# Re-timing the per-batch schedule: projection, second norm, gating, scatter and output store moved later; normalisation, transposes and first Q/K products moved earlier

A Trainium2 kernel in raw Bass, reviewed for correctness before it was run.

## The reference

~~~python
import numpy as np
import jax
import jax.numpy as jnp
def _softmax(x, axis=-1):
    return jax.nn.softmax(x, axis=axis)
def _gelu(x):
    return jax.nn.gelu(x, approximate=True)
def _silu(x):
    return jax.nn.silu(x)
def _sigmoid(x):
    return jax.nn.sigmoid(x)
def _layernorm(x, axis=-1, eps=1e-05):
    m = jnp.mean(x, axis=axis, keepdims=True)
    v = jnp.var(x, axis=axis, keepdims=True)
    return (x - m) / jnp.sqrt(v + eps)
def _scatter_add(tgt, idx, src, axis=0):
    return tgt.at[idx].add(src)
def _segment_sum(src, seg, n):
    return jax.ops.segment_sum(src, seg, n)
kernel_name = 'mk_audio_tower_d1_tok_audfeat1024_r4_675259'
def setup_inputs(seed: int=0):
    np.random.seed(seed)
    _w = jnp.asarray
    def _rec_inputs():
        import jax
        import jax.numpy as jnp
        _rk = jax.random.key(seed)
        x = -0.000124254 + 0.999853 * jax.random.normal(jax.random.fold_in(_rk, 1), (8, 750, 256), jnp.float32)
        return x
    x = _rec_inputs()
    def _L0_tok_setup():
        import jax, jax.numpy as jnp
        import numpy as np
        CONTEXT = (-3, 0, 3)
        SUBSAMPLING = 1
        FEAT_DIM = 256
        OUT_DIM = 256
        key = jax.random.key(seed)
        k1, k2, k3 = jax.random.split(key, 3)
        mb, t = (32, 250)
        x = jax.random.normal(k1, (mb, t, FEAT_DIM), dtype=jnp.float32)
        in_dim = FEAT_DIM * len(CONTEXT)
        scale = 1.0 / np.sqrt(in_dim)
        W = jax.random.uniform(k2, (OUT_DIM, in_dim), dtype=jnp.float32, minval=-scale, maxval=scale)
        b = jax.random.uniform(k3, (OUT_DIM,), dtype=jnp.float32, minval=-scale, maxval=scale)
        return {'input': x, 'W': W, 'b': b}
    _L0_tok_all = _L0_tok_setup()
    _L0_tok_in = {k: v for k, v in _L0_tok_all.items() if k in ('W', 'b')}
    del _L0_tok_all
    def _L0_attn_setup():
        import math
        import jax, jax.numpy as jnp
        import numpy as np
        N_EMBD = 256
        N_HEAD = 16
        key = jax.random.key(seed)
        ks = jax.random.split(key, 6)
        C = N_EMBD
        scale = 1.0 / math.sqrt(C)
        x = jax.random.normal(ks[0], (2, 512, C), dtype=jnp.float32)
        Wk = jax.random.normal(ks[1], (C, C), dtype=jnp.float32) * scale
        Wq = jax.random.normal(ks[2], (C, C), dtype=jnp.float32) * scale
        Wv = jax.random.normal(ks[3], (C, C), dtype=jnp.float32) * scale
        Wp = jax.random.normal(ks[4], (C, C), dtype=jnp.float32) * scale
        bp = jax.random.normal(ks[5], (C,), dtype=jnp.float32) * scale
        return {'x': x, 'Wk': Wk, 'Wq': Wq, 'Wv': Wv, 'Wp': Wp, 'bp': bp}
    _L0_attn_all = _L0_attn_setup()
    _L0_attn_in = {k: v for k, v in _L0_attn_all.items() if k in ('Wk', 'Wq', 'Wv', 'Wp', 'bp')}
    del _L0_attn_all
    def _L0_ffn_setup():
        import jax, jax.numpy as jnp
        import numpy as np
        B, S, D, H, E, K = (4, 512, 256, 1024, 4, 2)
        key = jax.random.key(seed)
        ks = jax.random.split(key, 7)
        s1 = 1.0 / np.sqrt(D)
        s2 = 1.0 / np.sqrt(H)
        return {'x': jax.random.normal(ks[0], (B, S, D), jnp.float32), 'w1': jax.random.uniform(ks[1], (E, D, H), jnp.float32, -s1, s1), 'b1': jax.random.uniform(ks[2], (E, H), jnp.float32, -s1, s1), 'w2': jax.random.uniform(ks[3], (E, H, D), jnp.float32, -s2, s2), 'b2': jax.random.uniform(ks[4], (E, D), jnp.float32, -s2, s2), 'wr': jax.random.uniform(ks[5], (D, E), jnp.float32, -s1, s1), 'br': jax.random.uniform(ks[6], (E,), jnp.float32, -s1, s1)}
    _L0_ffn_all = _L0_ffn_setup()
    _L0_ffn_in = {k: v for k, v in _L0_ffn_all.items() if k in ('w1', 'b1', 'w2', 'b2', 'wr', 'br')}
    del _L0_ffn_all
    return {'x': x, 'L0_tok_W': _L0_tok_in['W'], 'L0_tok_b': _L0_tok_in['b'], 'L0_attn_Wk': _L0_attn_in['Wk'], 'L0_attn_Wq': _L0_attn_in['Wq'], 'L0_attn_Wv': _L0_attn_in['Wv'], 'L0_attn_Wp': _L0_attn_in['Wp'], 'L0_attn_bp': _L0_attn_in['bp'], 'L0_ffn_w1': _L0_ffn_in['w1'], 'L0_ffn_b1': _L0_ffn_in['b1'], 'L0_ffn_w2': _L0_ffn_in['w2'], 'L0_ffn_b2': _L0_ffn_in['b2'], 'L0_ffn_wr': _L0_ffn_in['wr'], 'L0_ffn_br': _L0_ffn_in['br']}
def reference(x, L0_tok_W, L0_tok_b, L0_attn_Wk, L0_attn_Wq, L0_attn_Wv, L0_attn_Wp, L0_attn_bp, L0_ffn_w1, L0_ffn_b1, L0_ffn_w2, L0_ffn_b2, L0_ffn_wr, L0_ffn_br):
    import jax
    import jax.numpy as jnp
    def _L0_tok_ref(input, W, b):
        import jax, jax.numpy as jnp
        import numpy as np
        CONTEXT = (-3, 0, 3)
        SUBSAMPLING = 1
        FEAT_DIM = 256
        OUT_DIM = 256
        mb, t, d = input.shape
        offsets = [c - CONTEXT[0] for c in CONTEXT]
        width = CONTEXT[-1] - CONTEXT[0]
        t_out = (t - width - 1) // SUBSAMPLING + 1
        x = jnp.concatenate([input[:, o:o + (t_out - 1) * SUBSAMPLING + 1:SUBSAMPLING, :] for o in offsets], axis=-1)
        return jnp.einsum('btd,od->bto', x, W) + b
    def _L0_attn_ref(x, Wk, Wq, Wv, Wp, bp):
        import math
        import jax, jax.numpy as jnp
        import numpy as np
        N_EMBD = 256
        N_HEAD = 16
        B, T, C = x.shape
        H = N_HEAD
        D = C // H
        def heads(W):
            return (x @ W.T).reshape(B, T, H, D).transpose(0, 2, 1, 3)
        k = heads(Wk)
        q = heads(Wq)
        v = heads(Wv)
        att = jnp.einsum('bhqd,bhkd->bhqk', q, k) / math.sqrt(D)
        causal = jnp.tril(jnp.ones((T, T), dtype=bool))
        att = jnp.where(causal, att, -jnp.inf)
        att = jax.nn.softmax(att, axis=-1)
        y = jnp.einsum('bhqk,bhkd->bhqd', att, v)
        y = y.transpose(0, 2, 1, 3).reshape(B, T, C)
        return y @ Wp.T + bp
    def _L0_ffn_ref(x, w1, b1, w2, b2, wr, br):
        import jax, jax.numpy as jnp
        import numpy as np
        B, S, D, H, E, K = (4, 512, 256, 1024, 4, 2)
        Bx, Sx, Dx = x.shape
        xf = x.reshape(-1, Dx)
        logits = xf @ wr + br
        topk_vals, topk_idx = jax.lax.top_k(logits, K)
        gates = jax.nn.softmax(topk_vals, axis=-1)
        h = jax.nn.gelu(jnp.einsum('nd,edh->enh', xf, w1) + b1[:, None, :], approximate=False)
        y = jnp.einsum('enh,ehd->end', h, w2) + b2[:, None, :]
        c = jnp.einsum('eh,ehd->ed', jax.nn.gelu(b1, approximate=False), w2) + b2
        c_sum = c.sum(axis=0)
        yt = jnp.transpose(y, (1, 0, 2))
        y_sel = jnp.take_along_axis(yt, topk_idx[:, :, None], axis=1)
        c_sel = c[topk_idx]
        out = jnp.einsum('nk,nkd->nd', gates, y_sel - c_sel + c_sum[None, None, :])
        return out.reshape(Bx, Sx, Dx)
    h = _L0_tok_ref(x, L0_tok_W, L0_tok_b)
    h = h + _L0_attn_ref(_layernorm(h, axis=-1), L0_attn_Wk, L0_attn_Wq, L0_attn_Wv, L0_attn_Wp, L0_attn_bp)
    h = h + _L0_ffn_ref(_layernorm(h, axis=-1), L0_ffn_w1, L0_ffn_b1, L0_ffn_w2, L0_ffn_b2, L0_ffn_wr, L0_ffn_br)
    return h
_drawn_inputs = setup_inputs
def setup_inputs(seed=0):
    import zlib
    import numpy as np
    out = dict(_drawn_inputs(seed))
    spreads = {}
    factors = {}
    for name, (base, spread) in spreads.items():
        noise = np.random.default_rng([zlib.crc32(name.encode()), seed]).standard_normal(out[name].shape)
        drawn = base * np.exp(spread * noise) if base else spread * noise
        out[name] = jnp.asarray(drawn.astype(out[name].dtype))
    for name, factor in factors.items():
        out[name] = (out[name] * factor).astype(out[name].dtype)
    return out
~~~

## The kernel before

This version passed the check below.

Parts that the change does not touch are left out, as marked.

~~~python
import numpy as np
import concourse.bass as bass
import concourse.mybir as mybir
from contextlib import ExitStack
fp32, fp32r, bf16 = mybir.dt.float32, mybir.dt.float32r, mybir.dt.bfloat16
i32, u32 = mybir.dt.int32, mybir.dt.uint32
ALU = mybir.AluOpType
ACT = mybir.ActivationFunctionType
AX = mybir.AxisListType
NB, T_IN, D = 8, 750, 256
SHIFTS = (0, 3, 6)
T = T_IN - SHIFTS[-1]
NT = 6
TT = T // NT
HALF = T // 2
NH, DH = 16, 16
NG, HG = 4, 4
KC = D // 128
EPS = 1e-5
NEG = -1.0e30
NE, TOP, H = 4, 2, 1024
NM = H // 128
DA = D + NE
XW = D + 8
CAP = NB * T + 384
BIG = 1 << 20
GATE_STEPS, PLACE_STEPS = 15, 11
assert TT * NT == T and TT <= 128 and HALF <= 512
NPART = 3
K_PARTS = (0, 1, 2, 0, 1, 0)
Q_PARTS = (2, 1, 0, 1, 0, 0)
assert sorted(zip(K_PARTS, Q_PARTS)) == [(k, q) for k in range(NPART) for q in range(NPART) if k + q < NPART]
ROWS = DH * len(K_PARTS)
HM = 128 // DH
MX = ([(5, h, 1, s * HALF, HALF) for h in range(HG) for s in range(2)]
      + [(4, h, 1, s * 310, 310) for h in range(HG) for s in range(2)]
      + [(i, h, 1, 0, (i + 1) * TT) for i in (3, 2) for h in range(HG)]
      + [(1, h, 2, 0, 2 * TT) for h in (0, 2)]
      + [(0, 0, 4, 0, TT)])
ST = ([[(0, h, s * HALF, HALF)] for h in range(HG) for s in range(2)]
      + [[(1, h, TT + s * 310, 310)] for h in range(HG) for s in range(2)]
      + [[(2, h, 2 * TT, 4 * TT)] for h in range(HG)]
      + [[(3, h, 3 * TT, 3 * TT), (5, h, 5 * TT, TT)] for h in range(HG)]
      + [[(4, h, 4 * TT, 2 * TT), (4, h + 1, 4 * TT, 2 * TT)] for h in (0, 2)])
NMX, NST = len(MX), len(ST)
MXB, STB, PAB = 2, 2, 2
assert (NG * NMX) % MXB == 0 and (NG * NST) % STB == 0
PV_ORDER = (0, 1, 2, 3, 5, 4)
PV_AFTER = (8, 16, 20, 24, 24, 26)
LEAD = 12
PV_LAG = 4
PB = 3
def part_at(n, t):
    return t if n // 2 % 2 == 0 else NPART - 1 - t
def later(value):
    return not isinstance(value, int) or value > 0
def mx_events(first, last):
    for u in range(first, last):
        yield "mx", u
        g, k = divmod(u, NMX)
        if g and k in (1, 3, 4):
            yield {1: "mx_row", 3: "mx_turn", 4: "mx_neg"}[k], g - 1
def front_events():
    yield "x_load", 0
    for p in range(2 * KC):
        yield "x", p
    for i in range(NT):
        yield "tok", i
    yield "x_load", 1
    yield "norm", 0
    for i in range(NT):
        yield "xn", i
    for n in range(4):
        yield "turn", n
    for p in range(3):
        yield "bias", p
    yield "h1_store", 0
    for m in range(KC):
        for n in range(4):
            yield "qk", 4 * m + n
        yield "load_stack", 2 * m
        yield "load_stack", 2 * m + 1
    yield from mx_events(0, NMX + LEAD)
def pv_events(g):
    for o in range(NT):
        yield NST * g + PV_AFTER[o] + PV_LAG, ("pv", (g, o))
    yield NST * (g + 1) + PV_LAG + 1, ("pv_copy", g)
def body_events(first, last):
    beside = {}
    def put(s, *event):
        beside.setdefault(s, []).append(event)
    for g in range(-1 if not first else 0, NG):
        for s, event in pv_events(g):
            if 0 <= s < NG * NST:
                put(s, *event)
    for i in range(NT):
        put(5 + i, "v", i)
        if not last:
            put(11 + 2 * i, "tok", i)
        if not first:
            put(23 + 2 * i, "proj", i)
    if not first:
        put(6, "fold", -1)
        put(10, "recip", -1)
        put(11, "spread_out", -1)
        put(14, "spread_in", -1)
        put(1, "scale", -2)
        put(20, "scale", -1)
        put(4, "late_stack", 2)
        put(19, "late_stack", NG - 1)
        put(36, "norm2", 0)
        for i, s in enumerate((39, 40, 42, 43, 45, 46)):
            put(s, "scale2", i)
        put(42, "h2_store", 0)
        for p, s in enumerate((48, 49, 51, 52)):
            put(s, "gate", p)
        put(54, "count", 0)
        put(55, "place", 0)
        put(56, "place", 1)
        for i, s in enumerate((58, 61, 64, 67, 71, 74, 78, 81, 84, 88, 91, 95)):
            put(s, "scatter", i)
    for g, s in ((0, 45), (1, 60), (2, 86)):
        put(s, "fold", g)
    put(73, "recip", 0)
    put(75, "spread_out", 0)
    put(79, "spread_in", 0)
    for n, (load, split, store) in enumerate(((2, 10, 13), (19, 26, 29), (47, 57, 62), (67, 76, 98))):
        put(load, "wload", n)
        put(split, "wsplit", n)
        put(store, "wstore", n)
    if not first:
        put(7, "res_load", -1)
    if last:
        put(73, "res_load", 0)
    if not last:
        for p in range(2 * KC):
            put(2 + 2 * p, "x", p)
        put(22, "norm", 0)
        for i in range(NT):
            put(24 + 2 * i, "xn", i)
        for n, s in enumerate((30, 32, 35, 36)):
            put(s, "turn", n)
        for p, s in enumerate((35, 36, 37)):
            put(s, "bias", p)
        put(53, "h1_store", 0)
        for n in range(4):
            put(38 + 3 * n, "qk", n)
            put(59 + 3 * n, "qk", n + 4)
        put(51, "load_stack", 0)
        put(72, "load_stack", 1)
        put(35, "x_load", 1)
    else:
        for s, kind in ((68, "mx_row"), (70, "mx_turn"), (72, "mx_neg")):
            put(s, kind, NG - 1)
        for m, s in enumerate(W2_SLOT):
            put(s, "w2_load", m)
    mx_at = NMX + LEAD
    mx_end = NG * NMX if last else NG * NMX + NMX + LEAD
    for s in range(NG * NST):
        want = min(NMX + LEAD + (s + 1) * NMX // NST, mx_end)
        g, k = divmod(s, NST)
        yield "st", s
        yield from mx_events(mx_at, want)
        mx_at = max(mx_at, want)
        for o in range(NT):
            if PV_AFTER[o] == k + 1:
                yield "mask", (g, o)
        yield from beside.get(s, ())
def bank_in_turn(events):
    held, turning = [], False
    for e in events:
        if turning and e[0] in ("v", "proj", "tok", "turn", "qk", "h1_store", "load_stack", "h2_store",
                                  "norm2", "scale2", "gate", "count", "place", "scatter"):
            held.append(e)
            continue
        yield e
        if e[0] == "mx_turn":
            turning = True
        if e[0] == "mx_neg":
            turning = False
            yield from held
            held = []
def tail_events():
    for s, event in sorted(pv_events(-1)):
        if s >= 0:
            yield event
    yield "fold", -1
    yield "prelude", 0
    yield "scale", -2
    for kind in ("recip", "spread_out", "spread_in", "scale"):
        yield kind, -1
    for i in range(NT):
        yield "proj", i
    yield "h2_store", 0
    yield "norm2", 0
    for i in range(NT):
        yield "scale2", i
    for p in range(4):
        yield "gate", p
    yield "count", 0
    yield "gelu", 0
    for p in range(2):
        yield "place", p
    yield "table", 0
    for i in range(TOP * NT):
        yield "scatter", i
HOLDERS = ("tok", "turn", "qk", "v", "proj", "count", "mx_turn")
def bank_table():
    table, used = {}, [0]
    def emit(events, b, a):
        for kind, n in events:
            if kind in HOLDERS:
                table[kind, b, a, n] = used[0] % PAB
                used[0] += 1
    over_batches(None, emit)
    return table
def over_batches(eng, emit):
    emit(front_events(), 0, 0)
    for b in range(NB):
        emit(bank_in_turn(body_events(b == 0, b == NB - 1)), b, b + 1)
    emit(tail_events(), NB, NB + 1)
TILE, TB = 384, 3
NTL = (TOP * NB * T + NE * (TILE - 1)) // TILE
NCH = NE * NM
BEHIND = 2
W1RUN = 2048
L1B, HFB, HPB, XGB = 4, 4, 4, 3
KMAX = -(-NB * T // TILE)
W2_SLOT = (46, 50, 54, 58, 76, 80, 96, 100)
def expert_events():
    yield "const", 0
    yield "const", 1
    yield "turn", (0, 0)
    yield "turn", (0, 1)
    for t in range(NTL):
        for s in range(NM):
            yield "l1", t * NM + s
            if t and s < BEHIND:
                yield "l2", t * NM + s - BEHIND
                if s == BEHIND - 1:
                    yield "y", t - 1
            if s >= BEHIND:
                yield "l2", t * NM + s - BEHIND
            if s == 0:
                yield "offset", t
                if t:
                    yield "offs", t - 1
            if t + 1 < NTL and s in (3, 5):
                yield "turn", (t + 1, s // 2 - 1)
    yield "offs", NTL - 1
    for s in range(BEHIND):
        yield "l2", NTL * NM + s - BEHIND
    yield "y", NTL - 1
def layer(nc, xT, tokWT, tokW, tokb, wkT, wqT, wvT, wpT, wp, bp, bcols, wr, br, wall, h1_s, qk_s, r_s, out, ws, xs, b1T, b2, base):
    with ExitStack() as es:
        memory = ExitStack()
        def sb(name, shape, dt=fp32):
            return memory.enter_context(nc.sbuf_tensor(name, shape, dt))
        def ps(name, shape):
            return memory.enter_context(nc.psum_tensor(name, shape, fp32))
        def keep(name, shape, dt=fp32):
            return es.enter_context(nc.sbuf_tensor(name, shape, dt))
        def keep_bank(name, shape):
            return es.enter_context(nc.psum_tensor(name, shape, fp32))
        tokw = [sb(f"tokw{p}", [128, 3 * KC, DA], fp32r) for p in range(2)]
        qkvw = [sb(f"qkvw{p}", [128, 3 * KC, D], fp32r) for p in range(2)]
        xraw = sb("xraw", [128, KC, T_IN])
        xp = [sb(f"xp{p}", [128, KC, T_IN], fp32r) for p in range(2)]
        xn = sb("xn", [TT, NT, D])
        xnT = [sb(f"xnT{p}", [128, KC, T], fp32r) for p in range(2)]
        h1 = sb("h1", [TT, NT, DA])
        parts = sb("parts", [128, PB, NPART, HALF], bf16)
        rest = sb("rest", [128, 2, HALF])
        tokb_row = sb("tokb_row", [TT, DA])
        wraw = sb("wraw", [128, 512])
        whi = sb("whi", [128, 512], fp32r)
        wlo = sb("wlo", [128, 512], fp32r)
        kst, qst = [], []
        for g in range(NG):
            kst.append(sb(f"kst{g}", [ROWS + NPART, HG, T], bf16))
            qst.append(sb(f"qst{g}", [ROWS + NPART, HG, T], bf16))
        projw = sb("projw", [128, KC, DA])
        bp_row = sb("bp_row", [TT, DA])
        ident = sb("ident", [128, 128])
        mask_row = sb("mask_row", [TT, T], bf16)
        unused = sb("unused", [TT, 2, 4 * TT], bf16)
        power = sb("power", [TT, NT])
        stats = sb("stats", [TT, NT, 6])
        mv = sb("mv", [TT, NT, 2])
        veps = sb("veps", [TT, NT])
        rstd = sb("rstd", [TT, NT])
        vaug = sb("vaug", [TT, NT, NH, DH + 1])
        mxp = sb("mxp", [TT, 2, HG * NT, 2])
        mxg = sb("mxg", [TT, HG * NT])
        negr = sb("negr", [HG * NT, TT])
        negp = sb("negp", [HG * NT, NPART, TT], bf16)
        prob = {0: sb("prob0", [128, HG, T]), 1: sb("prob1", [128, HG, T - TT]),
                2: sb("prob2", [TT, HG, 4 * TT]), 4: sb("prob4", [TT, HG, 2 * TT])}
        prob35 = sb("prob35", [TT, HG, 4 * TT])
        spare = sb("spare", [128, 4 * T])
        yT = spare[:, 0:2 * T].rearrange("p (c t) -> p c t", c=2)
        praw = spare[:, 2 * T:4 * T].rearrange("p (c t) -> p c t", c=2)
        sums = sb("sums", [2 * HG * NT, TT])
        invs = sb("invs", [2 * HG * NT, TT])
        invb = sb("invb", [128, T])
        res = sb("res", [TT, NT, DA])
        wr_sb = sb("wr_sb", [128, KC, NE])
        bcol = sb("bcol", [128, KC, 2])
        wr_sum = sb("wr_sum", [TT, NE])
        br_row = sb("br_row", [TT, NE])
        earlier = sb("earlier", [TT, TT], bf16)
        every = sb("every", [TT, TT], bf16)
        ones = sb("ones", [128, TT])
        before = sb("before", [TT, NE, NE])
        restart = sb("restart", [TT, NE, NT])
        xrow = sb("xrow", [TT, NT, XW])
        stats2 = sb("stats2", [TT, NT, 6])
        mv2 = sb("mv2", [TT, NT, 2])
        veps2 = sb("veps2", [TT, NT])
        rstd2 = sb("rstd2", [TT, NT])
        logit = sb("logit", [TT, NT, NE])
        above = sb("above", [TT, NT, NE, NE])
        level = sb("level", [TT, NT, NE, NE])
        rank = sb("rank", [TT, NT, NE])
        chosen = sb("chosen", [TT, NE, NT])
        upto = sb("upto", [TT, NE, NT])
        rowsum = sb("rowsum", [TT, NE], bf16)
        picked = sb("picked", [TT, NT, NE])
        spot = [sb(f"spot{k}", [TT, NT, NE]) for k in range(TOP)]
        total = sb("total", [TT, NT])
        margin = sb("margin", [TT, NT, NE])
        tanh = sb("tanh", [TT, NT, NE])
        pre = sb("pre", [TT, NE])
        place = sb("place", [TT, TOP, NT], i32)
        mxb = [ps(f"mxb{i}", [128, 512]) for i in range(MXB)]
        stb = [ps(f"stb{i}", [128, 512]) for i in range(STB)]
        pvb = ps("pvb", [128, 2, 512])
        pabs = [ps(f"pab{i}", [128, 512]) for i in range(PAB)]
        pab = pabs[0]
        bank_at = bank_table()
        memory.close()
        w2p = [keep(f"w2p{p}", [128, NE, NM, D], fp32r) for p in range(2)]
        w1s = [keep("w1s0", [128, 2, KC, H], fp32r)]
        yo = keep("yo", [128, 2, TB, D])
        b1c = keep("b1c", [128, NCH])
        gb1 = keep("gb1", [128, NCH])
        gb1p = [keep(f"gb1p{p}", [128, NCH], fp32r) for p in range(2)]
        b2row = keep("b2row", [128, NE, D])
        crow = keep("crow", [128, NE, D])
# ... lines 350 to 379 left out
        def sem(name):
            return es.enter_context(nc.semaphore(name))
# ... lines 382 to 421 left out
        TABLE_STEPS = 15
# ... lines 423 to 432 left out
        def _(sp):
            sp.dma_start(tok_stage[:, :, 0:D], tokWT.rearrange("(c p) d -> p c d", p=128)).then_inc(w_loaded, 16)
            for n, w in enumerate((wkT, wqT, wvT)):
                sp.dma_start(qkv_stage[:, KC * n:KC * n + KC, :], w.rearrange("(c p) d -> p c d", p=128)).then_inc(w_loaded, 16)
            sp.dma_start(tokb_row[:, 0:D], tokb.partition_broadcast(TT)).then_inc(rows_loaded, 16)
# ... lines 438 to 444 left out
            def emit(events, b, a):
                for kind, n in events:
                    if kind == "qk":
                        sp.wait_ge(qk_low, a * 8 + n + 1)
                        sp.dma_start(qk_s[a, n // 2 % 2, n // 4, :, :, :, n % 2 * HALF:(n % 2 + 1) * HALF]
                                     .rearrange("t r h c -> (r h) t c"),
                                     parts[:, (a * 8 + n) % PB, :, :]).then_inc(parts_stored[(a * 8 + n) % PB], 16)
                    if kind in ("load_stack", "late_stack"):
                        to = a if kind == "load_stack" else b
                        for i in range(PB):
                            sp.wait_ge(parts_stored[i], 16 * ((to * 8 + n // 2 * 4 + 3 - i) // PB + 1))
# ... lines 456 to 520 left out
        def _(pool):
# ... lines 522 to 548 left out
            def emit(events, b, a):
                for kind, n in events:
# ... lines 551 to 565 left out
                    if kind == "bias":
# ... lines 567 to 570 left out
                        pool.tensor_tensor(h1[:, 2 * n:2 * n + 2, :], h1[:, 2 * n:2 * n + 2, :],
                                           bp_row[:, :].unsqueeze(1).broadcast_to([TT, 2, DA]), ALU.add).then_inc(h1_bias, 1)
                    if kind == "norm2":
                        pool.wait_ge(veps2_ready, b)
                        pool.tensor_tensor(rstd2[:, :], veps2[:, :], power[:, :], ALU.pow).then_inc(rstd2_ready, 1)
                    if kind == "scatter":
# ... lines 577 to 580 left out
                        pool.indirect_dma_start(
                            out=xs, out_offset=bass.IndirectOffsetOnAxis(ap=place[:, k, i:i + 1].bitcast(u32), axis=0),
                            in_=xrow[:, i, :], in_offset=None, bounds_check=NE * CAP - 1).then_inc(scattered, 16)
                    if kind == "mask":
# ... lines 585 to 596 left out
                    if kind == "wsplit":
# ... lines 598 to 602 left out
                        pool.tensor_tensor(wlo[:, :], wraw[:, :], whi[:, :].bitcast(fp32), ALU.subtract).then_inc(wlo_ready, 1)
                    if kind == "qk":
                        pool.wait_ge(qk_evac, a * 8 + n + 1)
                        pool.tensor_copy(parts[:, (a * 8 + n) % PB, part_at(n, 1), :], rest[:, n % 2, :]).then_inc(qk_mid, 1)
# ... lines 607 to 631 left out
        def _(act):
# ... lines 633 to 637 left out
            def emit(events, b, a):
                for kind, n in events:
                    held, at = {"place": ("count", 0), "mx_neg": ("mx_turn", n)}.get(kind, (kind, n))
                    if held in HOLDERS:
                        pab = pabs[bank_at[held, b, a, at]]
# ... lines 643 to 666 left out
                    if kind == "res_load":
# ... lines 668 to 673 left out
                        act.dma_start(res[:, :, :], h1_s[at].rearrange("(i p) d -> p i d", p=TT)).then_inc(res_loaded, 16)
                    if kind == "h2_store":
                        act.wait_ge(proj_evac, b * NT)
                        act.dma_start(out[b - 1].rearrange("(i p) d -> p i d", p=TT), res[:, :, 0:D]).then_inc(h2_stored, 16)
# ... lines 678 to 681 left out
                    if kind == "wstore":
                        act.wait_ge(wlo_ready, b * 4 + n + 1)
                        for w, half in enumerate((whi, wlo)):
                            act.dma_start(ws[b, :, w, 512 * n:512 * n + 512], half[:, :].bitcast(fp32)).then_inc(wsplit_stored, 16)
                    if kind == "pv_copy":
# ... lines 687 to 698 left out
                    if kind == "turn":
                        act.wait_ge(turn_full, a * 4 + n + 1)
                        c, half = n % 2, n // 2
                        act.activation(xnT[0][:, c, half * HALF:(half + 1) * HALF], pab[:, 0:HALF], ACT.Copy).then_inc(turn_top, 1)
                    if kind == "qk":
                        act.wait_ge(qk_full, a * 8 + n + 1)
                        if a * 8 + n >= PB:
                            act.wait_ge(parts_stored[(a * 8 + n) % PB], 16 * ((a * 8 + n) // PB))
                        act.activation(parts[:, (a * 8 + n) % PB, part_at(n, 0), :], pab[:, 0:HALF], ACT.Copy).then_inc(qk_top, 1)
                    if kind == "count":
                        act.wait_ge(gate_step, (b - 1) * GATE_STEPS + 13)
                        if later(b - 1):
# ... lines 711 to 720 left out
        def _(dve):
# ... lines 722 to 737 left out
            def emit(events, b, a):
                for kind, n in events:
                    held, at = {"place": ("count", 0), "mx_neg": ("mx_turn", n)}.get(kind, (kind, n))
                    if held in HOLDERS:
                        pab = pabs[bank_at[held, b, a, at]]
                    if kind == "tok":
# ... lines 744 to 749 left out
                        if n == NT - 1:
# ... lines 751 to 754 left out
                            dve.tensor_scalar(veps[:, :], mv[:, :, 1], EPS, None, ALU.add).then_inc(veps_ready, 1)
                    if kind == "xn":
                        if n == 0:
                            dve.wait_ge(rstd_ready, a + 1)
                            if later(a):
                                dve.wait_ge(turn_full, a * 4)
                        dve.tensor_scalar(xn[:, n, :], h1[:, n, 0:D], mv[:, n, 0:1], rstd[:, n:n + 1],
                                          ALU.subtract, ALU.mult).then_inc(xn_ready, 1)
                    if kind == "turn":
                        dve.wait_ge(turn_top, a * 4 + n + 1)
                        c, half = n % 2, n // 2
                        dve.tensor_tensor(xnT[1][:, c, half * HALF:(half + 1) * HALF], pab[:, 0:HALF],
                                          xnT[0][:, c, half * HALF:(half + 1) * HALF].bitcast(fp32),
                                          ALU.subtract).then_inc(turn_evac, 1)
                    if kind == "qk":
                        dve.wait_ge(qk_top, a * 8 + n + 1)
                        if later(a * 8 + n - 1):
# ... lines 772 to 807 left out
                    if kind == "recip":
# ... lines 809 to 812 left out
                        dve.reciprocal(invs[:, :], sums[:, :]).then_inc(inv_ready, 1)
                    if kind == "proj":
                        dve.wait_ge(proj_full, b * NT + (n + 1 - NT))
                        if n == 0:
# ... lines 817 to 819 left out
                        dve.bn_stats(stats2[:, n, :], res[:, n, 0:D]).then_inc(bn2_done, 1)
                    if kind == "norm2":
                        dve.wait_ge(bn2_done, b * NT)
                        for i in range(NT):
# ... lines 824 to 833 left out
                    if kind == "gate":
# ... lines 835 to 867 left out
                        if n == 3:
# ... lines 869 to 874 left out
                            dve.tensor_tensor_scan(upto[:, :, :].rearrange("p e i -> p (e i)"), restart[:, :, :].rearrange("p e i -> p (e i)"),
                                                   chosen[:, :, :].rearrange("p e i -> p (e i)"), 0.0, ALU.mult, ALU.add
                                                   ).then_inc(gate_step, 1)
                    if kind == "place":
                        g = (b - 1) * PLACE_STEPS
                        small = [TT, NT, NE]
# ... lines 881 to 891 left out
                        if n == 1:
# ... lines 893 to 896 left out
                            for k in range(TOP):
                                with nc.allow_low_precision(reason="whole numbers below 2**24"):
                                    dve.tensor_reduce(place[:, k, :], spot[k][:, :, :], AX.X, ALU.add).then_inc(place_step, 1)
                            dve.wait_ge(tanh_ready, b)
                            dve.tensor_scalar(tanh[:, :, :], tanh[:, :, :], 0.5, 0.5, ALU.mult, ALU.add).then_inc(place_step, 1)
# ... lines 902 to 940 left out
        def _(pe):
# ... lines 942 to 967 left out
            def split_product(out, lhs, rhs):
                steps = [(c, x, w) for c in range(len(lhs[0])) for x, w in ((0, 0), (0, 1), (1, 0))]
                for n, (c, x, w) in enumerate(steps):
                    done = nc.tensor.matmul(out, lhs[x][c], rhs[w][c], start=(n == 0), stop=(n == len(steps) - 1))
                return done
            def emit(events, b, a):
                for kind, n in events:
                    held, at = {"place": ("count", 0), "mx_neg": ("mx_turn", n)}.get(kind, (kind, n))
                    if held in HOLDERS:
                        pab = pabs[bank_at[held, b, a, at]]
# ... lines 978 to 984 left out
                    if kind == "turn":
# ... lines 986 to 988 left out
                        for i in range(3):
                            done = nc.tensor.transpose(pab[:, TT * i:TT * i + TT], xn[:, 3 * half + i, 128 * c:128 * c + 128],
                                                       ident[0:TT, 0:TT])
                        done.then_inc(turn_full, 1)
                    if kind == "qk":
                        m, which, half = n // 4, n // 2 % 2, n % 2
                        pe.wait_ge(turn_evac, a * 4 + 2 * half + 2)
# ... lines 996 to 1000 left out
                    if kind == "v":
                        pe.wait_ge(turn_evac, b * 4 + 4)
                        take_bank(pab, v_evac, b * NT + n + 1)
                        split_product(pab[0:TT, 0:D],
                                      [[xnT[p][:, c, TT * n:TT * n + TT] for c in range(KC)] for p in range(2)],
                                      [[qkvw[p][:, 2 * KC + c, :] for c in range(KC)] for p in range(2)]).then_inc(v_full, 1)
                    if kind == "proj":
                        if n == 0:
                            pe.wait_ge(scaled, 2 * b)
# ... lines 1010 to 1013 left out
                        done.then_inc(proj_full, 1)
                    if kind == "count":
                        pe.wait_ge(gate_step, (b - 1) * GATE_STEPS + 14)
                        take_bank(pab, place_step, (b - 1) * PLACE_STEPS + 2)
# ... lines 1018 to 1087 left out
        def _(pool):
            rows_out = out.rearrange("b t d -> (b t) d")
            pool.wait_ge(h2_stored, NB * 16)
            for t in range(NTL):
                pool.wait_ge(xg_loaded[t % XGB], 16 * (t // XGB + 1))
                if t:
                    pool.wait_ge(out_stored, t * TB * 16)
                for i, ids in enumerate(row_ids(t)):
                    pool.indirect_dma_start(out=acc[:, i, :], out_offset=None, in_=rows_out,
                                            in_offset=bass.IndirectOffsetOnAxis(ap=ids, axis=0),
                                            bounds_check=NB * T - 1, oob_is_err=False).then_inc(acc_loaded[i], 16)
                for i in range(TB):
                    pool.wait_ge(acc_loaded[i], (t + 1) * 16)
                    pool.wait_ge(y_evac, t * TB + i + 1)
                    pool.tensor_tensor(acc[:, i, :], acc[:, i, :], yo[:, t % 2, i, :], ALU.add).then_inc(acc_added, 1)
                for i, ids in enumerate(row_ids(t)):
                    pool.wait_ge(acc_added, t * TB + i + 1)
                    pool.indirect_dma_start(out=rows_out, out_offset=bass.IndirectOffsetOnAxis(ap=ids, axis=0),
# ... lines 1106 to 1188 left out
        def _(pe):
            pe.wait_ge(table_step, TABLE_STEPS)
            owners = {}
            for kind, n in expert_events():
# ... lines 1193 to 1219 left out
                if kind == "l1":
# ... lines 1221 to 1227 left out
                    passes = [(c, x, w) for c in range(KC) for w, x in ((0, 0), (0, 1), (1, 0))]
                    for k, (c, x, w) in enumerate(passes):
                        done = nc.tensor.matmul(l1b[n % L1B][:, 0:TILE], w1s[t % 2][:, w, c, 128 * m:128 * m + 128],
                                                x2T[x][:, t % 2, c, :], start=(k == 0), stop=(k == len(passes) - 1))
# ... lines 1232 to 1247 left out
def program(nc, x, tok_WT, tok_W, tok_b, WkT, WqT, WvT, WpT, Wp, bp, bcols, wr, br, wall, b1T, b2, out):
    h1_s = nc.dram_tensor("h1_s", [NB, T, DA], fp32, kind="Internal").ap()
    r_s = nc.dram_tensor("r_s", [2 * HG * NT, TT], fp32, kind="Internal").ap()
    qk_s = nc.dram_tensor("qk_s", [NB, 2, KC, NPART, DH, HM, T], bf16, kind="Internal").ap()
    ws = nc.dram_tensor("ws", [2 * NE, 128, 2, KC * H], fp32, kind="Internal").ap()
    xs = nc.dram_tensor("xs", [NE * CAP, XW], fp32, kind="Internal").ap()
    with ExitStack() as es:
        base = es.enter_context(nc.sbuf_tensor("base", [TT, NE], fp32))
        layer(nc, x, tok_WT, tok_W, tok_b, WkT, WqT, WvT, WpT, Wp, bp, bcols, wr, br, wall,
              h1_s, qk_s, r_s, out, ws, xs, b1T, b2, base)
def kernel(x, L0_tok_W, L0_tok_b, L0_attn_Wk, L0_attn_Wq, L0_attn_Wv, L0_attn_Wp, L0_attn_bp,
# ... lines 1259 to 1274 left out
    args = [nc.dram_tensor(name, a.shape, mybir.dt.from_np(a.dtype), kind="ExternalInput").ap()
            for name, a in arrays.items()]
    out = nc.dram_tensor("out", (NB, T, D), fp32, kind="ExternalOutput").ap()
# ... lines 1278 to 1280 left out
~~~

## The change

The change redistributes work over the 104 score slots of each batch body. The next batch's normalise, transpose, bias and first four Q/K products move up, so that the first stack load can go out at slot 48 instead of 51. The previous batch's output projection moves to slots 37 to 47, and its second norm, gating, placement and row scatter follow at 50 to 101. The store of its residual rows, which nothing needs soon, goes to slot 84, away from the busy middle of the body.

~~~diff
--- before.py
+++ after.py
@@ -97,9 +97,9 @@
         put(5 + i, "v", i)
         if not last:
             put(11 + 2 * i, "tok", i)
         if not first:
-            put(23 + 2 * i, "proj", i)
+            put(37 + 2 * i, "proj", i)
     if not first:
         put(6, "fold", -1)
         put(10, "recip", -1)
         put(11, "spread_out", -1)
@@ -107,18 +107,18 @@
         put(1, "scale", -2)
         put(20, "scale", -1)
         put(4, "late_stack", 2)
         put(19, "late_stack", NG - 1)
-        put(36, "norm2", 0)
-        for i, s in enumerate((39, 40, 42, 43, 45, 46)):
+        put(50, "norm2", 0)
+        for i, s in enumerate((52, 53, 55, 56, 58, 59)):
             put(s, "scale2", i)
-        put(42, "h2_store", 0)
-        for p, s in enumerate((48, 49, 51, 52)):
+        put(84, "h2_store", 0)
+        for p, s in enumerate((60, 61, 63, 64)):
             put(s, "gate", p)
-        put(54, "count", 0)
-        put(55, "place", 0)
-        put(56, "place", 1)
-        for i, s in enumerate((58, 61, 64, 67, 71, 74, 78, 81, 84, 88, 91, 95)):
+        put(65, "count", 0)
+        put(66, "place", 0)
+        put(67, "place", 1)
+        for i, s in enumerate((70, 73, 75, 78, 81, 84, 87, 89, 92, 95, 98, 101)):
             put(s, "scatter", i)
     for g, s in ((0, 45), (1, 60), (2, 86)):
         put(s, "fold", g)
     put(73, "recip", 0)
@@ -136,18 +136,18 @@
         for p in range(2 * KC):
             put(2 + 2 * p, "x", p)
         put(22, "norm", 0)
         for i in range(NT):
-            put(24 + 2 * i, "xn", i)
-        for n, s in enumerate((30, 32, 35, 36)):
+            put(24 + i, "xn", i)
+        for n, s in enumerate((27, 28, 30, 31)):
             put(s, "turn", n)
-        for p, s in enumerate((35, 36, 37)):
+        for p, s in enumerate((29, 30, 31)):
             put(s, "bias", p)
         put(53, "h1_store", 0)
         for n in range(4):
-            put(38 + 3 * n, "qk", n)
+            put(33 + 3 * n, "qk", n)
             put(59 + 3 * n, "qk", n + 4)
-        put(51, "load_stack", 0)
+        put(48, "load_stack", 0)
         put(72, "load_stack", 1)
         put(35, "x_load", 1)
     else:
         for s, kind in ((68, "mx_row"), (70, "mx_turn"), (72, "mx_neg")):
~~~

## The check

The check is the build for the chip, then a run in the instruction-level simulator with its race detector on. The run must end, and the outputs must be finite and agree with the reference within bounds. The ways it can end:

A. it passes
B. a data race: two accesses to the same memory (SBUF, PSUM or DRAM) that nothing orders, a PSUM bank conflict among them
C. a semaphore race: a wait that different increments can meet, or an increment or clear that is not ordered with a wait and can change what the wait sees
D. deadlock or hang: instructions wait on each other for ever, whether the build finds the cycle, the simulator stops, or the run times out
E. NaN or inf turns up in an output or on the way
F. wrong values: finite, but they differ from the reference by more than the check allows
G. a read of memory that was never written or still holds another tile's data, or an access out of bounds
H. the build refuses the kernel: no space, an operand or instruction that the hardware rules do not allow, or a check of the builder such as low-precision accumulation
I. the chip stops the program with an error

## The review, before the run

All engines walk one event list, so moving an event moves it in every queue. Cross-engine waits survive a move if the producing event stays earlier in the list, or if its queue can still reach it. The slot range is 4·26 = 104, so the last scatter at 101 still fires.

**Normalise, transpose, bias.** `xn` i is at 24+i and `turn` at 27, 28, 30, 31. Turns 0 and 1 read `xn` 0–2 (done by 26), and turns 2 and 3 read `xn` 3–5 (done by 29). `bias` p at 29–31 rewrites `h1` blocks 2p and 2p+1, whose `xn` readers sit at 29 or earlier. Bias 0 shares slot 29 with `xn` 5, which is inserted first. Safe.

**Q/K and stacks.** `qk` 0–3 are at 33, 36, 39, 42, after turn 3 at 31. `load_stack` 0 at 48 waits on `parts_stored`, whose stores SP issues by 42. Group 0's score products end at slot 25, so its stacks are free. Safe.

**PSUM rotation.** `bank_table()` is recomputed from the same list. `count` at 65 now has `qk` 6 in its slot and `place` at 66 and 67. The `qk` takes the other bank. `qk` 7 at 68 returns to the count bank behind `take_bank(pab, place_step, ...)`, and DVE runs both `place` events earlier. `proj` interleaved with `qk` at 37–47 alternates banks in the same way. Safe.

**Attention output.** `proj` reads `yT` until 47 while `fold` 0 stays at 45. If fold writes `yT`, it likely already waits on projection progress: the earlier `pv_copy` at 31 never covered projections ending at 33. PE can reach slot 47 without anything later in the queue that issues the fold: score 47 needs only the exp of slot 45, which precedes the fold. A stall, not a cycle.

**Gate, place, scatter.** `gate` 60–64, `count` 65, `place` 66–67 and `scatter` 70–101 keep their order. The next body's `scale2` starts at 52, well after.

**Residual buffer `res`, the least trusted place.** It is a single buffer. ACT issues both its refill (`res_load`, `act.dma_start(res[:, :, :], h1_s[at]...)`) and its store (`h2_store`, `act.dma_start(out[b - 1]..., res[:, :, 0:D])`). In ordinary bodies the refill at slot 7 follows the previous body's store at 84, which is fine.

The last body has a second refill that did not move: `if last: put(73, "res_load", 0)`. It loads batch 7's rows for the tail. The store of batch 6's rows, `put(84, "h2_store", 0)`, is under `if not first`, so it also runs in that body. It used to be at 42, ahead of 73, and is now behind it. `bank_in_turn` can only delay `h2_store`, and it does not hold `res_load`.

The refill's waits are not shown. It overwrites bytes that the store's DMA reads, and the Trainium skill's page "DMA: Bandwidth & Descriptors" says that sharing a queue does not order two DMAs. The version that passed the race detector therefore likely has a wait on `h2_stored`.

Bodies 1 to 6 give 6·16 = 96 increments, and the seventh store in body 7 gives 112. A refill with at = 7 needs 112. When ACT reaches slot 73 the semaphore can reach only 96, because the seventh store sits later in ACT's own in-order queue. ACT waits for ever. PE then stops for want of freed score banks, and the other queues follow.

If that wait were missing or too small, batch 6's rows would be overwritten before being stored, giving a race or wrong output. A pass would need the refill to be harmless, and it is not.

**Build, numerics, NaN.** No shape, operand or arithmetic changed. The `w2p` overlay in the last body covers front-end tiles (`tokw` to part of `h1`), which the delayed projection and gating do not use.

Chances: A 4%, B 5%, C 1%, D 85%, E 0.5%, F 3%, G 1%, H 0.3%, I 0.2%.

Forecast: D

## The result

The version deadlocked.

~~~text
DeadlockException: Deadlock detected!
simulate(): machine quiescent with 42 timeline(s) still parked — deadlock:
  core 0 I-10042: parked on SemWait { wait: SyncWait { sync_type: semaphore, id: 147, ant_name: Some("folded0"), wait_mode: sem_ge_imm, wait_value: Some(1280), wait_reg: None }, receive_overhead_ns: 11 }
  core 0 I-17473: parked on DeviceAcquire { device: Engine { engine: PE, component: WAIT_STAGE }, role: OTHER, parts: DeviceParts { mask: 65535, mode: 0 } }
  core 0 I-17473: parked on SemWait { wait: SyncWait { sync_type: semaphore, id: 140, ant_name: Some("exp_done"), wait_mode: sem_ge_imm, wait_value: Some(803), wait_reg: None }, receive_overhead_ns: 29 }
  core 0 I-17474: parked on DeviceAcquire { device: Engine { engine: PE, component: WAIT_STAGE }, role: OTHER, parts: DeviceParts { mask: 65535, mode: 0 } }
  core 0 I-17476: parked on DeviceAcquire { device: Engine { engine: PE, component: WAIT_STAGE }, role: OTHER, parts: DeviceParts { mask: 65535, mode: 0 } }
  core 0 I-17477: parked on DeviceAcquire { device: Engine { engine: PE, component: WAIT_STAGE }, role: OTHER, parts: DeviceParts { mask: 65535, mode: 0 } }
  core 0 I-17478: parked on DeviceAcquire { device: Engine { engine: PE, component: WAIT_STAGE }, role: OTHER, parts: DeviceParts { mask: 65535, mode: 0 } }
  core 0 I-17479: parked on DeviceAcquire { device: Engine { engine: PE, component: WAIT_STAGE }, role: OTHER, parts: DeviceParts { mask: 65535, mode: 0 } }
  core 0 I-17480: parked on DeviceAcquire { device: Engine { engine: PE, component: WAIT_STAGE }, role: OTHER, parts: DeviceParts { mask: 65535, mode: 0 } }
  core 0 I-17481: parked on DeviceAcquire { device: Engine { engine: PE, component: WAIT_STAGE }, role: OTHER, parts: DeviceParts { mask: 65535, mode: 0 } }
  core 0 I-17483: parked on DeviceAcquire { device: Engine { engine: PE, component: ISSUE_QUEUE }, role: OTHER, parts: DeviceParts { mask: 65535, mode: 0 } }
  core 0 I-2326: parked on SemWait { wait: SyncWait { sync_type: semaphore, id: 140, ant_name: Some("exp_done"), wait_mode: sem_ge_imm, wait_value: Some(804), wait_reg: None }, receive_overhead_ns: 35 }
  core 0 I-2328: parked on DeviceAcquire { device: Engine { engine: Pool, component: WAIT_STAGE }, role: OTHER, parts: DeviceParts { mask: 65535, mode: 0 } }
  core 0 I-2330: parked on DeviceAcquire { device: Engine { engine: Pool, component: WAIT_STAGE }, role: OTHER, parts: DeviceParts { mask: 65535, mode: 0 } }
[cut]
~~~

## The repair

A later version passed the same check. Against the failing version:

~~~diff
--- before.py
+++ after.py
@@ -105,27 +105,27 @@
         put(11, "spread_out", -1)
         put(14, "spread_in", -1)
         put(1, "scale", -2)
         put(20, "scale", -1)
         put(4, "late_stack", 2)
         put(19, "late_stack", NG - 1)
         put(50, "norm2", 0)
         for i, s in enumerate((52, 53, 55, 56, 58, 59)):
             put(s, "scale2", i)
-        put(84, "h2_store", 0)
+        put(60 if last else 84, "h2_store", 0)
         for p, s in enumerate((60, 61, 63, 64)):
             put(s, "gate", p)
         put(65, "count", 0)
         put(66, "place", 0)
         put(67, "place", 1)
         for i, s in enumerate((70, 73, 75, 78, 81, 84, 87, 89, 92, 95, 98, 101)):
             put(s, "scatter", i)
-    for g, s in ((0, 45), (1, 60), (2, 86)):
+    for g, s in ((0, 50), (1, 60), (2, 86)):
         put(s, "fold", g)
     put(73, "recip", 0)
     put(75, "spread_out", 0)
     put(79, "spread_in", 0)
     for n, (load, split, store) in enumerate(((2, 10, 13), (19, 26, 29), (47, 57, 62), (67, 76, 98))):
         put(load, "wload", n)
         put(split, "wsplit", n)
         put(store, "wstore", n)
     if not first:
~~~

## Which parts matter

Each of these was run through the same check:

- only the part of the repair at lines 114 to 114 (from `put(84, "h2_store", 0)`) of the failing version: passed the check
- only the part of the repair at lines 122 to 122 (from `for g, s in ((0, 45), (1, 60), (2, 86)):`) of the failing version: deadlocked, as before

## Why

The fault is the order of two events in the last body (b = 7). Both are ACT DMAs on the single buffer `res`.

**Code order.** In the last body the refill `put(73, "res_load", 0)`, under `if last:`, comes first on ACT. It fetches batch 7's rows for the tail. The store of batch 6's rows is `put(84, "h2_store", 0)`, under `if not first:`. It comes eleven slots later on the same in-order queue. Before the change the store was at 42, ahead of the refill.

**Who waits.** The refill overwrites bytes that the store has still to read, so it likely waits for `h2_stored`. That wait is in lines left out and is inferred here.
- `pool.wait_ge(h2_stored, NB * 16)` shows 16 per store.
- Bodies 1 to 6 give 96, and the refill needs the seventh store, so 112.
- That store stands behind the refill in ACT's own queue, so ACT waits for itself.

Bodies 1 to 6 are spared. Their only refill is at slot 7, ahead of their own store; in bodies 2 to 6 it needs the store of the body before, and in body 1 no store has been made yet.

**The message.** With one `exp_done` per score unit (inferred), seven bodies give 7·104 = 728.
- PE waits for 803. Two score banks mean that unit s of the last body waits for the exp of unit s−2, a count of 728 + s − 1. So s = 76, and the missing exp is unit 74's. Unit 75 got past 802, so the count stands at exactly 802.
- A parked instruction for which no engine is printed, listed just before parked Pool ones, waits for 804 = 728 + 52 + 24. That fits the `mask` events of group 2 after slot 75.
- So the exp of unit 73 finished and that of unit 74 did not. If ACT takes each exp at its unit's slot (those lines are left out), the refill lies between them.

**The repair.** `put(60 if last else 84, "h2_store", 0)` puts the last body's store ahead of its refill and after the last `proj` at slot 47. Applied alone, this line passed. It is a cure: the order is again one that can be met, and nothing in the repair removes a wait. Ordinary bodies keep slot 84.

Moving `fold` 0 from 45 to 50 is not part of the cure. Applied alone it deadlocked as before, and the store's line passed without it. What it gains is not shown.

**Not settled.** The list is cut after part of its 42 parked timelines, and no `h2_stored` wait is in what is printed. The wait on `folded0` for 1280, which is 80 increments of 16, is not accounted for. Its engine, its place and the DMAs per `fold` are in lines left out. The part runs show that moving the store ends the deadlock, so this wait does not need the `fold` line changed.

## On a chip

It would hang on a chip too: ACT's queue is in order, and the increment it waits for comes from a DMA that the same queue issues later. This rests on the code, on the inferred wait and on the Trainium skill's page "Debugging Trainium Hangs", which names unsatisfiable semaphore waits as a cause of hangs; no chip run is shown.

## The review in hindsight

The review named the fault, its place and the letter. The deciding step was to look for a second event on `res` that had not moved: "The last body has a second refill that did not move". It then noted that `put(84, "h2_store", 0)` also runs in that body, and compared 73 with 84 on one queue.

It inferred the hidden wait from the fact that the earlier version passed the race detector, and said that the wait was not shown. Its prediction that PE stops for want of score banks matches the `exp_done` wait for 803.

Its verdict on `fold` 0 at 45, "A stall, not a cycle", also held: the store's line alone passed with `fold` still at 45. It did not foresee a wait parked on `folded0`, and said only that "the other queues follow".

## What to carry to other kernels

When an event moves in a static schedule, list every other event on the same buffer, those under first-trip and last-trip conditions included, and compare slots within each such trip. A store and the refill of its single buffer on one in-order queue must stand with the store first. Otherwise a correct wait between them can never be met. In a deadlock message, reduce the wait values by the per-trip count: for a semaphore that one engine raises by one per instruction in order, the last wait that was passed and the first that was not bound where its producer stopped.
